# A change to a kernel

A Trainium2 kernel in raw Bass. Each change is traced through the code before it is run; then its result is given, and at the end why.

## The inputs

From the reference program:

~~~python
kernel_name = 'mk_adaln_d2_jaxref_r8_4f40ed'
~~~

The reference program's inputs, by name, type and shape:

~~~text
L0_attn_x: float32 [16, 512, 128]
L0_attn_w_attn: float32 [128, 384]
L0_attn_w_proj: float32 [128, 128]
L0_ffn_W_r: float32 [128, 128]
L0_ffn_W_k: float32 [128, 128]
L0_ffn_W_v: float32 [128, 128]
L0_ffn_mu_r: float32 [128]
L0_ffn_mu_k: float32 [128]
L0_c: float32 [16, 128]
L0_wmod: float32 [128, 768]
L1_attn_Wq: float32 [128, 128]
L1_attn_Wk: float32 [128, 128]
L1_attn_Wv: float32 [128, 128]
L1_attn_Wg: float32 [128, 128]
L1_attn_Wo: float32 [128, 128]
L1_attn_gn_w: float32 [128]
L1_attn_gn_b: float32 [128]
L1_ffn_Wqkv: float32 [384, 128]
L1_ffn_bqkv: float32 [384]
L1_ffn_Wo: float32 [128, 128]
L1_ffn_bo: float32 [128]
L1_ffn_g1: float32 [128]
L1_ffn_be1: float32 [128]
L1_ffn_g2: float32 [128]
L1_ffn_be2: float32 [128]
L1_ffn_Wg: float32 [8, 128]
L1_ffn_W1: float32 [8, 128, 512]
L1_ffn_b1: float32 [8, 512]
L1_ffn_W2: float32 [8, 512, 128]
L1_ffn_b2: float32 [8, 128]
L1_c: float32 [16, 128]
L1_wmod: float32 [128, 768]
~~~

## The kernel

This version passes the check below. Parts that the changes do not touch are left out, as marked.

~~~python
from contextlib import ExitStack
import concourse.bass as bass
from concourse import mybir
F32 = mybir.dt.float32
I32 = mybir.dt.int32
U32 = mybir.dt.uint32
ALU = mybir.AluOpType
ACT = mybir.ActivationFunctionType
AX = mybir.AxisListType
B, T, C = 16, 512, 128
P = 128
TPB = T // P
NT = B * TPB
H, D = 16, 8
# ... lines 15 to 17 left out
FH, FD = 4, 32
E, DF = 8, 512
FC = DF // P
SLOTS = 71
NEG = -1e30
ds = bass.ds
W_PROJT, W_RT, W_KT, W_Q1, W_K1, W_V1, W_G1, W_FQ, W_FK, W_FV, W_FO = range(11)
SA0, CA0, SB0, CB0, SA1, CA1 = range(6)
MU_R, MU_K, GN_W, GN_B, BQ, BK, BV, G1, BE1 = range(9)
# ... lines 27 to 30 left out
def prologue(nc, A, K):
    with ExitStack() as ctx:
        sb = lambda n, s, d=F32: ctx.enter_context(nc.sbuf_tensor(n, s, d))
        sem = lambda n: ctx.enter_context(nc.semaphore(n))
        ps = [ctx.enter_context(nc.psum_tensor(f"p0_{i}", [P, 512], F32)) for i in range(8)]
# ... lines 36 to 53 left out
        bo_ps, vrep, zset, stats = sem("bo_ps"), sem("vrep"), sem("zset"), sem("stats0")
# ... lines 55 to 66 left out
        with nc.Block() as block:
# ... lines 68 to 94 left out
            def _(act):
                for i, w in enumerate(raws[0:8]):
                    act.dma_start(raw[:, i, :], w).then_inc(s_w, 16)
                act.wait_ge(csT, 1)
                act.activation(sc[:, :], ps[0][:, 0:32], ACT.Silu).then_inc(silu_done, 1)
                for g in range(3):
                    n = min(4, 11 - 4 * g)
                    act.wait_ge(wt_ps, g + 1)
                    act.activation(K.W[:, 4 * g:4 * g + n, :].rearrange("p a b -> p (a b)"), ps[2 + g][:, 0:n * P],
                                   ACT.Copy).then_inc(wt_done, 1)
                act.wait_ge(wt_ps, 4)
                act.activation(K.wg8[:, :], ps[5][:, 0:E], ACT.Copy).then_inc(wt_done, 1)
                for g in range(12):
                    act.wait_ge(wg_ps, g + 1)
                    act.activation(K.wgate[:, g // 4, 4 * (g % 4):4 * (g % 4) + 4, :].rearrange("p a b -> p (a b)"),
                                   ps[6 + g % 2][:, :], ACT.Copy).then_inc(wg_done, 1)
            @block.tensor
            def _(pe):
# ... lines 113 to 117 left out
                for i, (l, k) in enumerate(kinds):
                    mm = pe.matmul(ps[1][:, 16 * i:16 * i + 16], wmod[l][:, k * P:(k + 1) * P],
# ... lines 120 to 125 left out
                for i in range(11):
                    o = ps[2 + i // 4][:, (i % 4) * P:(i % 4 + 1) * P]
                    if i == W_V1:
                        mm = pe.matmul(o, raw[:, i, :], K.cmat[:, :], start=True, stop=True)
                    else:
                        mm = pe.transpose(o, raw[:, i, :], K.ident[:, :])
                    if i % 4 == 3 or i == 10:
                        mm.then_inc(wt_ps, 1)
                pe.transpose(ps[5][:, 0:E], raw8[:, :], K.ident[0:E, 0:E]).then_inc(wt_ps, 1)
                pe.wait_ge(wt_done, 4)
                lhs = [K.W[:, W_PROJT, :], raw[:, 11, :], K.wo1[:, :]]
                for g in range(12):
# ... lines 138 to 140 left out
                    for j in range(4):
                        mm = pe.matmul(ps[6 + g % 2][:, j * P:(j + 1) * P], lhs[g // 4], diag[:, g % 2, j, :],
                                       start=True, stop=True)
                    mm.then_inc(wg_ps, 1)
                pe.wait_ge(vrep, 1)
                pe.matmul(ps[5][:, P:2 * P], bv_rep[:, :], K.W[:, W_FO, :], start=True, stop=True).then_inc(bo_ps, 1)
# ... lines 147 to 152 stand in the diff
            @block.vector
            def _(v):
                count = [0]
                def link(ins):
                    count[0] += 1
                    ins.then_inc(chain, 1)
                    v.wait_ge(chain, count[0])
                def clamp(out, x, tmp):
                    link(v.scalar_tensor_tensor(out=tmp[0], in0=x, scalar=-1.0, in1=x, op0=ALU.mult, op1=ALU.max))
                    link(v.tensor_scalar(tmp[1], x, 0.0, 2.0, ALU.is_ge, ALU.mult))
# ... lines 163 to 165 left out
                def x_stats(n):
                    if n % 16 == 0:
                        v.wait_ge(K.x_in[n // 16], 16)
                    tile_stats(v, K, K.X, n, stats)
# ... lines 170 to 193 left out
def finish_stats_vector(v, K, var_ready, std_ready, rstd_ready, part=0, n=slice(0, NT)):
    mean0, m20, mean1, m21 = (K.bn[:, n, i] for i in (1, 2, 4, 5))
    v.tensor_tensor(K.diff[:, n], mean0, mean1, ALU.subtract).then_inc(var_ready, 1)
    v.tensor_tensor(K.var[:, n], m20, m21, ALU.add).then_inc(var_ready, 1)
    v.wait_ge(var_ready, 5 * part + 2)
    v.scalar_tensor_tensor(out=K.std[:, n], in0=K.diff[:, n], scalar=P / 4.0, in1=K.diff[:, n],
                           op0=ALU.mult, op1=ALU.mult).then_inc(var_ready, 1)
    v.wait_ge(var_ready, 5 * part + 3)
    v.tensor_tensor(K.var[:, n], K.var[:, n], K.std[:, n], ALU.add).then_inc(var_ready, 1)
    v.tensor_tensor(K.diff[:, n], mean0, mean1, ALU.add).then_inc(var_ready, 1)
    v.wait_ge(std_ready, part + 1)
    v.reciprocal(K.rstd[:, n], K.std[:, n]).then_inc(rstd_ready, 1)
    v.wait_ge(rstd_ready, 2 * part + 1)
    v.wait_ge(var_ready, 5 * part + 5)
    v.scalar_tensor_tensor(out=K.nmr[:, n], in0=K.diff[:, n], scalar=-0.5, in1=K.rstd[:, n],
                           op0=ALU.mult, op1=ALU.mult).then_inc(rstd_ready, 1)
def finish_stats_scalar(act, K, var_ready, std_ready, rstd_ready, part=0, n=slice(0, NT)):
    act.wait_ge(var_ready, 5 * part + 4)
    act.activation(K.std[:, n], K.var[:, n], ACT.Sqrt, bias=K.eps[:, 0:1], scale=1.0 / P).then_inc(std_ready, 1)
    act.wait_ge(rstd_ready, 2 * part + 2)
def tile_stats(v, K, x, n, done):
    v.bn_stats(K.bn[:, ds(n, 1), :].rearrange("p a f -> p (a f)"), x[:, ds(n, 1), :].rearrange("p a f -> p (a f)"))\
     .then_inc(done, 1)
def attention(nc, A, K, layer):
# ... lines 218 to 221 left out
    with ExitStack() as ctx:
        sb = lambda n, s, d=F32: ctx.enter_context(nc.sbuf_tensor(f"a{layer}_{n}", s, d))
        sem = lambda n: ctx.enter_context(nc.semaphore(f"a{layer}_{n}"))
        pb = lambda n: ctx.enter_context(nc.psum_tensor(f"a{layer}_{n}", [P, 512], F32))
        pS = [pb(f"pS{c}") for c in range(3)]
        pR, pT, pQ, pI, pO = pb("pR"), pb("pT"), pb("pQ"), pb("pI"), pb("pO")
# ... lines 228 to 253 left out
        var_ready, std_ready, rstd_ready = sem("var"), sem("std"), sem("rstd")
        half_done, tab_in = sem("half_done"), sem("tab_in")
        xn_ready, xn_T, hT_ready = sem("xn_ready"), sem("xn_T"), sem("hT_ready")
        qkv_ps, v_ready, e_ready, qk_ready = sem("qkv_ps"), sem("v_ready"), sem("e_ready"), sem("qk_ready")
# ... lines 258 to 262 left out
        den_done, rec_done, y_ready, y_T, yT_ready = (sem("den_done"), sem("rec_done"), sem("y_ready"),
# ... lines 264 to 270 stand in the diff
        def tile(t, n):
            return t[:, ds(n, 1), :].rearrange("p a f -> p (a f)")
        def column(t, n):
            return t[:, ds(n, 1)]
# ... lines 275 to 282 left out
        def pe_transpose_x(pe, b):
            for t in range(TPB):
                pe.wait_ge(xn_ready, 4 * b + t + 1)
                if t == 0:
                    wait(pe, hT_ready if layer == 0 else gate_ready, b)
# ... lines 288 to 358 left out
        def pe_states(pe, b, t):
            n = 4 * b + t
            pe.wait_ge(kv_ready, n + 1)
            flat = kv[:, t % 2, :, :, :].rearrange("p h j i -> p (h j i)")
            for c, (h0, h1) in enumerate(heads):
                wait(pe, t_done, 3 * (n - 1) + c + 1)
                pe.matmul(pS[c][:, 0:(h1 - h0) * SC], K.utri[:, :], flat[:, h0 * SC:h1 * SC],
                          start=True, stop=True).then_inc(u_done, 1)
# ... lines 367 to 443 left out
        def vec_sum(v, b, t):
# ... lines 445 to 447 left out
            rows = D
            if t > 0:
                v.wait_ge(inter_ready, 3 * b + t)
                rows = D + 1
# ... lines 452 to 481 left out
        def vec_y(v, n, t):
            v.wait_ge(rec_done, n + 1)
            wait(v, y_T, n)
            v.tensor_tensor(y[:, :].rearrange("p (h j) -> p h j", h=H), nd[:, t % 2, :, 0:D],
                            rec.unsqueeze(2).to_broadcast([P, H, D]), ALU.mult).then_inc(y_ready, 1)
        def vec_residual(v, b, t):
            m = 4 * b + t
            v.wait_ge(proj_ps, m + 1)
            wait(v, x_done, m)
            x = tile(K.X, m)
            v.tensor_tensor(x, pO[:, 0:P], x, ALU.add).then_inc(x_done, 1)
# ... lines 493 to 495 left out
            act.activation(gate[:, half * T:(half + 1) * T], pT[:, :], ACT.Silu).then_inc(gate_ready, 1)
# ... lines 497 to 505 stand in the diff
                    pe_state_sum(pe, b, t)
                if not last:
                    pe_qkv(pe, b + 1, t)
                if near(b, t, -3):
                    pe_project(pe, *near(b, t, -3))
                if not last:
                    if layer == 1 and t == 1:
                        pe_gate(pe, b + 1)
                if near(b, t, -2):
                    pe_transpose_y(pe, *near(b, t, -2))
                if t < 3:
                    pe_transpose_q(pe, b, t + 1)
                if t == 3 and not last and not (isinstance(b, int) and b == B - 2):
                    pe_transpose_x(pe, b + 2)
        def act_batch(act, b, half, last=False, more=True):
# ... lines 521 to 542 left out
        def vec_batch(v, b, last=False):
            for t in range(TPB):
                before, out, done = near(b, t, -1), near(b, t, -3), near(b, t, -4)
# ... lines 546 to 567 left out
        def pool_batch(pool, b, half, last=False):
# ... lines 569 to 577 left out
        with nc.Block() as block:
            @block.tensor
            def _(pe):
                pe_transpose_x(pe, 0)
                for t in range(TPB):
# ... lines 583 to 592 stand in the diff
                pe_batch(pe, B - 1, last=True)
                pe_project(pe, B - 1, 1)
                pe_transpose_y(pe, B - 1, 2)
                pe_project(pe, B - 1, 2)
                pe_transpose_y(pe, B - 1, 3)
                pe_project(pe, B - 1, 3)
            @block.scalar
            def _(act):
                finish_stats_scalar(act, K, var_ready, std_ready, rstd_ready)
# ... lines 602 to 612 left out
                with act.Fori(0, B // 2 - 2) as i:
# ... lines 614 to 617 left out
                act_batch(act, B - 1, 1, last=True, more=False)
                if layer == 1:
                    act_square(act, B - 1, 3)
                act_yT(act, B - 1, 2)
# ... lines 622 to 627 stand in the diff
                finish_stats_vector(v, K, var_ready, std_ready, rstd_ready)
                for t in range(TPB):
                    vec_qk(v, 0, t, start=True)
                vec_batch(v, 0)
                with v.Fori(1, B - 1) as b:
                    vec_batch(v, b)
                vec_batch(v, B - 1, last=True)
                vec_sum(v, B - 1, 3)
                if layer == 1:
                    vec_var(v, NT - 1)
                vec_residual(v, B - 1, 1)
                if layer == 0:
                    vec_den(v, NT - 1, 3)
                vec_rec(v, NT - 1)
                vec_y(v, NT - 1, 3)
# ... lines 643 to 648 stand in the diff
            @block.gpsimd
            def _(pool):
                if layer == 1:
                    pool.tensor_tensor(K.gw[:, :], K.rows[:, 2, :], K.tab[:, 2, :], ALU.mult).then_inc(gw_ready, 1)
                    for t in range(3):
                        pool_rope(pool, 0, t)
                pool_kv(pool, 0, 0)
                pool_batch(pool, 0, 0)
                with pool.Fori(0, B // 2 - 1) as i:
                    pool_batch(pool, 2 * i + 1, 1)
                    pool_batch(pool, 2 * i + 2, 0)
                pool_batch(pool, B - 1, 1, last=True)
                if layer == 1:
                    for t in (1, 2, 3):
                        pool_gate(pool, B - 1, t, 1)
            @block.sync
            def _(sp):
                if layer == 0:
# ... lines 667 to 670 left out
                    for i, v in enumerate(("g1", "be1", "g2", "be2")):
                        sp.dma_start(K.rows[:, i, :], row(A["L1_ffn_" + v]).to_broadcast([P, P])).then_inc(tab_in, 16)
                    sp.dma_start(K.w1[:, :, 0:DF], A["L1_ffn_W1"].rearrange("e d f -> d e f")).then_inc(tab_in, 16)
                    sp.dma_start(K.w2[:, :, :, :], A["L1_ffn_W2"].rearrange("e (c p) f -> p e c f", p=P)).then_inc(tab_in, 16)
                    sp.dma_start(K.w1[:, :, DF + FC:], A["L1_ffn_b2"].rearrange("(a e) f -> a e f", a=1)
                                 .to_broadcast([P, E, P])).then_inc(tab_in, 16)
                    sp.wait_ge(tab_in, 10 * 16)
                if layer == 1:
                    sp.wait_ge(gw_ready, 1)
# ... lines 680 to 690 stand in the diff
        sb = lambda n, s, d=F32: ctx.enter_context(nc.sbuf_tensor(f"f_{n}", s, d))
        sem = lambda n: ctx.enter_context(nc.semaphore(f"f_{n}"))
        pb = lambda n: [ctx.enter_context(nc.psum_tensor(f"f_{n}{i}", [P, 512], F32)) for i in range(2)]
        pT, pK, pR, pV = pb("pT"), pb("pK"), pb("pR"), pb("pV")
        xn = sb("xn", [P, TPB, P])
        h = sb("h", [P, 2, T + 1])
        d, xr, xk, kr, ka, sg, vm = (sb(n, [P, 2, T]) for n in ("d", "xr", "xk", "kr", "ka", "sg", "vm"))
        var_ready, std_ready, rstd_ready = sem("var"), sem("std"), sem("rstd")
        xn_ready, xn_T, h_ready, col_zero = sem("xn_ready"), sem("xn_T"), sem("h_ready"), sem("col_zero")
        d_ready, xr_ready, xk_ready = sem("d_ready"), sem("xr_ready"), sem("xk_ready")
# ... lines 701 to 706 stand in the diff
                act.activation(xn[:, t, :], K.X[:, ds(4 * b + t, 1), :].rearrange("p a f -> p (a f)"), ACT.Identity,
                               bias=K.nmr[:, ds(4 * b + t, 1)], scale=K.rstd[:, ds(4 * b + t, 1)]).then_inc(xn_ready, 1)
        def act_h(act, b, p):
            act.wait_ge(xn_T, 4 * b + 4)
            wait(act, xr_ready, b - 1)
            act.activation(h[:, p, 1:T + 1], pT[p][:, :], ACT.Identity, bias=K.mod[:, SB0, ds(b, 1)],
                           scale=K.mod[:, CB0, ds(b, 1)]).then_inc(h_ready, 1)
        def pe_h(pe, b, p):
            for t in range(TPB):
# ... lines 716 to 718 left out
                pe.transpose(pT[p][:, t * P:(t + 1) * P], xn[:, t, :], K.ident[:, :]).then_inc(xn_T, 1)
# ... lines 720 to 731 left out
        def pe_kr(pe, b, p):
# ... lines 733 to 737 left out
            for t in range(TPB):
                mm = pe.matmul(pR[p][:, t * P:(t + 1) * P], xr[:, p, t * P:(t + 1) * P], K.W[:, W_RT, :],
# ... lines 740 to 749 left out
        def act_sigmoid(act, b, p):
            act.wait_ge(r_ps, b + 1)
            wait(act, vm_ready, b - 1)
            act.activation(sg[:, p, :], pR[p][:, :], ACT.Sigmoid).then_inc(sg_ready, 1)
        def pe_v(pe, b, p):
            pe.wait_ge(ka_ready, b + 1)
            wait(pe, vm_ready, b - 1)
            for t in range(TPB):
                mm = pe.matmul(pV[p][:, t * P:(t + 1) * P], ka[:, p, t * P:(t + 1) * P],
                               K.wgate[:, 1, ds(b, 1), :].rearrange("p a f -> p (a f)"), start=True, stop=True)
            mm.then_inc(v_ps, 1)
        def vec_gate(v, b, p):
            v.wait_ge(v_ps, b + 1)
            v.wait_ge(sg_ready, b + 1)
            wait(v, x_done, b)
            v.tensor_tensor(vm[:, p, :], pV[p][:, :], sg[:, p, :], ALU.mult).then_inc(vm_ready, 1)
        def vec_stats(v, b):
            for t in range(TPB):
                tile_stats(v, K, K.X, 4 * b + t, bn_done)
        def vec_residual(v, b, p):
# ... lines 770 to 775 stand in the diff
            if there(s - 1):
# ... lines 777 to 790 left out
        def vec_step(v, s, p):
# ... lines 792 to 798 left out
                vec_residual(v, s - 1, 1 - p)
# ... lines 800 to 808 stand in the diff
            for s in range(B - 4, B + 1):
                step(e, s, s % 2)
# ... lines 811 to 819 stand in the diff
                act_normalise(act, 0)
                act_h(act, 0, 0)
                act_normalise(act, 1)
                act_h(act, 1, 1)
                act_normalise(act, 2)
                run(act, act_step)
            @block.vector
# ... lines 827 to 843 stand in the diff
        sb = lambda n, s, d=F32: ctx.enter_context(nc.sbuf_tensor(f"m_{n}", s, d))
        sem = lambda n: ctx.enter_context(nc.semaphore(f"m_{n}"))
        pb = lambda n: ctx.enter_context(nc.psum_tensor(f"m_{n}", [P, 512], F32))
# ... lines 847 to 863 stand in the diff
        sum_ready, rc_ready, pn_ready, pc_ready = sem("sum_ready"), sem("rc_ready"), sem("pn_ready"), sem("pc_ready")
        o_ps, oT_ready, w_ps, u_ready, bn_done = sem("o_ps"), sem("oT_ready"), sem("w_ps"), sem("u_ready"), sem("bn_done")
        gb = sb("gb", [P, P])
# ... lines 867 to 883 stand in the diff
        chain, hot_ready, c_ps = sem("chain"), sem("hot_ready"), sem("c_ps")
# ... lines 885 to 889 left out
        def spare(at, n):
            return K.X[:, at:at + (n + P - 1) // P, :].rearrange("p a f -> p (a f)")[:, 0:n]
# ... lines 892 to 895 left out
        beyond = spare(48, SLOTS * E).rearrange("p (j e) -> p j e", e=E)
# ... lines 897 to 904 stand in the diff
                act.activation(xn[:, t, :], K.X[:, ds(4 * g + t, 1), :].rearrange("p a f -> p (a f)"), ACT.Identity,
                               bias=K.nmr[:, ds(4 * g + t, 1)], scale=K.rstd[:, ds(4 * g + t, 1)]).then_inc(xn_ready, 1)
        def pool_h(pool, g):
            pool.wait_ge(xn_ready, 4 * g + 4)
            wait(pool, h_ready, g)
            pool.tensor_tensor(h1[:, :, :], xn[:, :, :], over(K.tab[:, 1, :]), ALU.mult).then_inc(h1_ready, 1)
# ... lines 911 to 913 left out
            pool.tensor_tensor(h[:, :, :], h1[:, :, :], over(K.tab[:, 0, :]), ALU.add).then_inc(h_ready, 1)
        def pool_h3(pool, g):
            pool.wait_ge(h_ready, g + 1)
            pool.tensor_tensor(K.U[:, ds(4 * g, 4), :], h[:, :, :], over(K.bo[:, :]), ALU.add).then_inc(h3_ready, 1)
        def pool_xb(pool, g):
            pool.wait_ge(xn_ready, 4 * g + 4)
            x = K.X[:, ds(4 * g, 4), :]
            pool.tensor_tensor(x, x, over(gb[:, :]), ALU.add).then_inc(xb_ready, 1)
# ... lines 922 to 926 left out
        def pe_T(pe, g):
# ... lines 928 to 930 left out
            for t in range(4):
                mm = pe.transpose(pT[:, t * P:(t + 1) * P], h[:, t, :], K.ident[:, :])
# ... lines 933 to 943 left out
        def pe_v(pe, g):
            wait(pe, v_ready, g)
            for t in range(4):
                mm = pe.matmul(pv[:, t * P:(t + 1) * P], hT[:, t * P:(t + 1) * P], K.W[:, W_FV, :],
# ... lines 948 to 1010 left out
        def sp_ax(sp, g):
            sp.wait_ge(pc_ready, g + 1)
            wait(sp, o_ps, g - 1)
            for c in range(4):
                rows = slice(32 * c, 32 * c + 32)
                sp.dma_start(ax[rows, g % 2, c, :], pc[rows, g % 2, :, :].rearrange("p a s -> p (a s)"))\
                  .then_inc(ax_in[g % 2], 16)
        def pe_values(pe, g):
# ... lines 1019 to 1021 left out
            for t in range(4):
                for hd in range(FH):
                    at = t * P + 32 * hd
                    mm = pe.matmul(pO[32 * hd:32 * hd + 32, t * P:(t + 1) * P].rearrange("p (c s) -> p c s", c=4),
# ... lines 1026 to 1032 left out
        def pe_out(pe, g):
            pe.wait_ge(oT_ready, g + 1)
            wait(pe, u_ready, g)
            for t in range(4):
                mm = pe.matmul(pU[:, t * P:(t + 1) * P], oT[:, t * P:(t + 1) * P], K.W[:, W_FO, :],
                               start=True, stop=True)
            mm.then_inc(w_ps, 1)
        def vec_u(v, g):
# ... lines 1041 to 1044 left out
            v.tensor_tensor(u, pU[:, :], u, ALU.add).then_inc(u_ready, 1)
# ... lines 1046 to 1051 left out
        def pe_u(pe, g):
# ... lines 1053 to 1055 left out
            if g == 13:
                pe.wait_ge(kc_ready, G)
            for t in range(4):
                mm = pe.transpose(u_bank(g)[:, t * P:(t + 1) * P], K.U[:, 4 * g + t, :], K.ident[:, :])
            mm.then_inc(u_T, 1)
# ... lines 1061 to 1073 stand in the diff
            for t in range(4):
                mm = pe.matmul(bank[:, (at + t) * E:(at + t + 1) * E], uT[:, g % 2, t * P:(t + 1) * P], wgc[:, :],
                               start=True, stop=True)
            mm.then_inc(l_ps, 1)
        def act_yn(act, g):
            act.wait_ge(u_T, g + 1)
            for n in range(4 * g, 4 * g + 4):
# ... lines 1081 to 1087 stand in the diff
        def pe_step(pe, s):
            if there(s):
# ... lines 1090 to 1121 left out
        def vec_step(v, s):
# ... lines 1123 to 1144 left out
        def run(e, step, before={}):
            for s in range(-4, G):
                if s in before:
                    before[s]()
                step(e, s)
        with nc.Block() as block:
# ... lines 1151 to 1160 stand in the diff
                sp.dma_start(iota[:, :], A["k_iota"]).then_inc(tab_in, 16)
# ... lines 1162 to 1164 left out
                rows = A["ys"][1:1 + B * T, :].rearrange("(g n p) f -> g p n f", p=P, n=4)
                def sp_rows(sp, g):
                    sp.wait_ge(xb_ready, g + 1)
                    sp.dma_start(rows[g][:, :, P:2 * P], K.X[:, 4 * g:4 * g + 4, :]).then_inc(row_out, 16)
                def sp_step(sp, s):
                    if there(s + 2):
                        sp_kx(sp, s + 2)
                    if there(s - 1):
# ... lines 1173 to 1179 stand in the diff
                for g in range(G):
                    sp.wait_ge(yn_ready, 4 * g + 4)
                    sp.dma_start(rows[g][:, :, 0:P], K.U[:, 4 * g:4 * g + 4, :]).then_inc(y_out, 16)
                sp.wait_ge(row_out, 16 * G)
                sp.wait_ge(y_out, 16 * (G + 1))
# ... lines 1185 to 1200 stand in the diff
                pe_u(pe, G - 4)
# ... lines 1202 to 1221 left out
                for q in range(8):
                    pe.wait_ge(at_b_done, q + 1)
                    pe.wait_ge(at_a_done, q + 1)
                    for n in range(8 * q, 8 * q + 8):
                        mm = pe.matmul(pv[0:SLOTS, 0:P], K.X[:, 16 + n % 16, 0:SLOTS], K.X[:, n % 16, :],
# ... lines 1227 to 1231 left out
            def _(act):
                run(act, act_step, before={k: lambda part=part, lo=lo, hi=hi: finish_stats_scalar(
                    act, K, var_ready, std_ready, rstd_ready, part, slice(4 * lo, 4 * hi))
                    for part, (k, lo, hi) in enumerate(PARTS)})
                early, late = len(PARTS), len(PARTS) + 1
                act_o(act, G - 2)
                act_uT(act, G - 4)
                finish_stats_scalar(act, K, var_ready, std_ready, rstd_ready, early, slice(0, 4 * EARLY))
                act_uT(act, G - 3)
                act_o(act, G - 1)
                act_yn(act, 0)
                act_uT(act, G - 2)
                act_uT(act, G - 1)
                finish_stats_scalar(act, K, var_ready, std_ready, rstd_ready, late, slice(4 * EARLY, NT))
                for g in range(1, G):
                    act_yn(act, g)
            @block.vector
            def _(v):
                count = [0]
                def link(ins):
                    count[0] += 1
                    ins.then_inc(chain, 1)
# ... lines 1254 to 1281 stand in the diff
                vec_transpose(v, G - 1)
                vec_u(v, G - 3)
                vec_stats(v, G - 3)
                early, late = len(PARTS), len(PARTS) + 1
                v.wait_ge(xn_ready, NT)
                v.wait_ge(bn_done, 4 * EARLY)
                finish_stats_vector(v, K, var_ready, std_ready, rstd_ready, early, slice(0, 4 * EARLY))
# ... lines 1289 to 1340 left out
                for q in range(8):
                    n, at = slice(8 * q, 8 * q + 8), 8 * (q % 2)
# ... lines 1343 to 1369 left out
                link(v.tensor_tensor(rowf[:, :], at_batch[:, :], at_step[:, :], ALU.add))
# ... lines 1371 to 1378 stand in the diff
                run(pool, pool_step)
                pool.wait_ge(row_out, 16 * G)
                pool.memset(reset, 1.0).then_inc(reset_set, 1)
                pool.wait_ge(reset_set, 1)
                pool.memset(by_expert(reset)[:, :, 0:1], 0.0).then_inc(reset_set, 1)
def run_experts(nc, A, K, row, row_z, expert, out):
    ROWS = 18
    AHEAD = 13
    with ExitStack() as ctx:
        sb = lambda n, s, d=F32: ctx.enter_context(nc.sbuf_tensor(f"x_{n}", s, d))
        sem = lambda n: ctx.enter_context(nc.semaphore(f"x_{n}"))
        pb = lambda n: ctx.enter_context(nc.psum_tensor(f"x_{n}", [P, 512], F32))
        pT, pA, pB, pZ = ([pb(f"{n}{i}") for i in range(2)] for n in ("pT", "pA", "pB", "pZ"))
        yl, o = sb("yl", [P, ROWS, 3 * P]), sb("o", [P, 4, P])
        yT, w1, hT = sb("yT", [P, 2, P]), sb("w1", [P, 4, DF + FC + P]), sb("hT", [P, 2, DF])
# ... lines 1394 to 1512 left out
            def _(pool):
                for j in range(AHEAD):
                    pool_gather(pool, j)
                for j in range(SLOTS):
                    if j + AHEAD < SLOTS:
                        pool_gather(pool, j + AHEAD)
                    if j >= 5:
                        pool_scatter(pool, j - 5)
                for j in range(SLOTS - 5, SLOTS):
                    pool_scatter(pool, j)
                for s in range(4):
                    pool.wait_ge(z_out[s], 16 * ((SLOTS + 3 - s) // 4))
            @block.tensor
            def _(pe):
                pe_T(pe, 0)
                pe_T(pe, 1)
                pe_h(pe, 0)
                for j in range(SLOTS):
                    e = load_expert(pe, j)
                    if j + 2 < SLOTS:
                        pe_T(pe, j + 2)
                    if j + 1 < SLOTS:
                        pe_h(pe, j + 1)
                    pe_z(pe, j, e)
            @block.scalar
            def _(act):
                for j in range(3):
                    act_w1(act, j)
                act_yT(act, 0)
                act_yT(act, 1)
                act_h(act, 0)
                for j in range(SLOTS):
                    if j + 2 < SLOTS:
                        act_yT(act, j + 2)
                    if j + 1 < SLOTS:
                        act_h(act, j + 1)
                    if j + 3 < SLOTS:
                        act_w1(act, j + 3)
                    if j >= 4 and j % 4 == 0:
                        act_sd(act, j // 4 - 1)
                act_sd(act, (SLOTS - 1) // 4)
# ... lines 1554 to 1615 left out
def build(nc, A, out):
    K = Kept()
    with ExitStack() as ctx:
        sb = lambda n, s, d=F32: ctx.enter_context(nc.sbuf_tensor(n, s, d))
        sem = lambda n: ctx.enter_context(nc.semaphore(n))
        K.X = sb("X", [P, NT, P])
        K.bn, K.diff, K.var, K.std = sb("bn", [P, NT, 6]), sb("diff", [P, NT]), sb("var", [P, NT]), sb("std", [P, NT])
        K.rstd, K.nmr, K.eps = sb("rstd", [P, NT]), sb("nmr", [P, NT]), sb("eps", [P, 1])
        K.ident, K.utri = sb("ident", [P, P]), sb("utri", [P, P])
        K.W = sb("W", [P, 11, P])
# ... lines 1626 to 1631 stand in the diff
            sb2 = lambda n, s, d=F32: early.enter_context(nc.sbuf_tensor(n, s, d))
            K.wgate = sb2("wgate", [P, 3, B, P])
            K.wqkv0, K.wo1, K.cmat = sb2("wqkv0", [P, 3 * P]), sb2("wo1", [P, P]), sb2("cmat", [P, P])
            K.blk = sb2("blk", [P, H, 9])
            K.rope_c, K.rope_s = sb2("rope_c", [P, TPB, 2 * P]), sb2("rope_s", [P, TPB, 2 * P])
# ... lines 1637 to 1641 left out
        K.U = sb("U", [P, NT, P])
# ... lines 1643 to 1646 left out
def clear_semaphores(nc):
    released = sorted(nc.released_uncleared_semaphores)
    with nc.Block() as block:
        @block.gpsimd
        def _(pool):
            start = 0
            for i in range(1, len(released) + 1):
                if i == len(released) or released[i] != released[i - 1] + 1:
                    pool.sem_clear(range(released[start], released[i - 1] + 1))
                    start = i
def kernel(**inputs):
# ... lines 1658 to 1661 left out
    arrays, A = {}, {}
    for name in _INS:
        a = np.ascontiguousarray(inputs[name])
        arrays[f"in_{name}_dram"] = a
        A[name] = nc.dram_tensor(f"in_{name}_dram", a.shape, mybir.dt.from_np(a.dtype), kind="ExternalInput").ap()
    for name, a in constants().items():
        arrays[f"in_{name}_dram"] = a
        A[name] = nc.dram_tensor(f"in_{name}_dram", a.shape, mybir.dt.from_np(a.dtype), kind="ExternalInput").ap()
    A["xs"] = nc.dram_tensor("xs", (B * T, C), F32, kind="Internal").ap()
    A["ys"] = nc.dram_tensor("ys", (B * T + 1, 3 * C), F32, kind="Internal").ap()
# ... lines 1672 to 1675 left out
~~~

## The check

Each version is built for the chip and then run in the instruction-level simulator with its race detector on. The run must end, and the outputs must be finite and agree with the reference within bounds. A version can fail by a data race, a semaphore race, a deadlock, NaN or inf, wrong values, a read of memory that it has not written, or a refusal by the build. The simulator fills memory that was never written with NaN and refuses most reads of bytes that still belong to an earlier tile.

## Change 1, to the kernel above

~~~diff
--- before.py
+++ after.py
@@ -147,6 +147,8 @@
             @block.gpsimd
             def _(pool):
                 pool.memset(K.eps[:, :], EPS).then_inc(zset, 1)
+                pool.memset(K.kx[:, :, :, :], 0.0).then_inc(zset, 1)
+                pool.memset(K.ax[:, :, :, :], 0.0).then_inc(zset, 1)
                 pool.wait_ge(diag_vec, 1)
                 for g in range(1, 12, 2):
                     diagonals(pool, g, diag_pool)
@@ -264,7 +266,7 @@
                                                       sem("y_T"), sem("yT_ready"))
         aff_done, sq_done, var_done, sd_done = sem("aff_done"), sem("sq_done"), sem("var_done"), sem("sd_done")
         proj_ps, x_done, bn_done, x_out = sem("proj_ps"), sem("x_done"), sem("bn_done"), sem("x_out")
-        gw_ready, gw_out = sem("gw_ready"), sem("gw_out")
+        gw_ready, gw_out, x_back = sem("gw_ready"), sem("gw_out"), sem("x_back")
         YT = P + H * J
         yT_read = yT_ready if layer == 0 else aff_done
         qk_free = qk_ready if layer == 0 else rope_read
@@ -497,9 +499,10 @@
         def pe_gate(pe, b):
             pe.wait_ge(hT_ready, b + 1)
             pe.matmul(pT[:, :], K.W[:, W_G1, :], hT[:, :], start=True, stop=True).then_inc(gate_ps, 1)
-        def pe_batch(pe, b, last=False):
+        def pe_batch(pe, b, last=False, first=False):
             for t in range(TPB):
-                pe_states(pe, b, t)
+                if not (first and t == 0):
+                    pe_states(pe, b, t)
                 if t > 0:
                     pe_inter(pe, b, t)
                 if t < 3:
@@ -583,10 +586,11 @@
                     pe_qkv(pe, 0, t, start=True)
                 if layer == 1:
                     pe_gate(pe, 0)
+                pe_states(pe, 0, 0)
                 pe_transpose_x(pe, 1)
                 pe.wait_ge(v_ready, 4)
                 pe.wait_ge(qk_free, 4)
-                pe_batch(pe, 0)
+                pe_batch(pe, 0, first=True)
                 with pe.Fori(1, B - 2) as b:
                     pe_batch(pe, b)
                 pe_batch(pe, B - 2)
@@ -622,6 +626,8 @@
                 if layer == 1:
                     act_sd(act, B - 1, 3)
                 act_yT(act, B - 1, 3)
+                if layer == 1:
+                    finish_stats_scalar(act, K, var_ready, std_ready, rstd_ready, 1, slice(0, 8))
             @block.vector
             def _(v):
                 v.memset(vv[:, :, :, :], 1.0).then_inc(ones_set, 1)
@@ -643,6 +649,12 @@
                 for t in (2, 3):
                     vec_residual(v, B - 1, t)
                 v.wait_ge(x_done, NT)
+                if layer == 1:
+                    v.wait_ge(x_back, 4 * 16)
+                    for n in range(8):
+                        tile_stats(v, K, K.X, n, bn_done)
+                    v.wait_ge(bn_done, 8)
+                    finish_stats_vector(v, K, var_ready, std_ready, rstd_ready, 1, slice(0, 8))
                 if layer == 0:
                     for n in range(NT - 4, NT):
                         tile_stats(v, K, K.X, n, bn_done)
@@ -680,11 +692,21 @@
                     rows = A["ys"][1:1 + B * T, :].rearrange("(g n p) f -> g p n f", p=P, n=4)
                     for g in range(NT // 4):
                         sp.dma_start(rows[g][:, :, 2 * P:], K.gw[:, :].unsqueeze(1).to_broadcast([P, 4, P])).then_inc(gw_out, 16)
-                    with sp.Fori(0, B) as b:
+                    by_batch = A["xs"].rearrange("(t p b) f -> b p t f", p=P, t=TPB)
+                    by_group = A["xs"].rearrange("(g n p) f -> g p n f", p=P, n=4)
+                    with sp.Fori(0, B - 1) as b:
                         sp.wait_ge(x_done, 4 * b + 4)
-                        sp.dma_start(A["xs"].rearrange("(t p b) f -> b p t f", p=P, t=TPB)[ds(b, 1), :, :, :]
-                                     .rearrange("o p t f -> (o p) t f"), K.X[:, ds(4 * b, 4), :]).then_inc(x_out, 16)
-                    sp.wait_ge(x_out, 16 * B)
+                        sp.dma_start(by_batch[ds(b, 1), :, :, :].rearrange("o p t f -> (o p) t f"),
+                                     K.X[:, ds(4 * b, 4), :]).then_inc(x_out, 16)
+                    for t in range(TPB):
+                        sp.wait_ge(x_done, 4 * (B - 1) + t + 1)
+                        sp.dma_start(by_batch[B - 1, :, t, :], K.X[:, 4 * (B - 1) + t, :]).then_inc(x_out, 16)
+                        if t == 0:
+                            sp.wait_ge(x_out, 16 * B)
+                            for g in range(4):
+                                sp.dma_start(K.X[:, 4 * g:4 * g + 4, :], by_group[g]).then_inc(x_back, 16)
+                    sp.wait_ge(x_out, 16 * (B + 3))
+                    sp.wait_ge(x_back, 4 * 16)
                     sp.wait_ge(gw_out, 16 * (NT // 4))
 def token_shift_ffn(nc, A, K):
     with ExitStack() as ctx:
@@ -701,6 +723,12 @@
         k_ps, r_ps, v_ps = sem("k_ps"), sem("r_ps"), sem("v_ps")
         kr_ready, ka_ready, sg_ready, vm_ready = sem("kr_ready"), sem("ka_ready"), sem("sg_ready"), sem("vm_ready")
         x_done, bn_done, b2_done = sem("x_done"), sem("bn_done"), sem("b2_done")
+        mean, be1, b1_raw, wg1 = sb("mean", [P, P]), sb("be1", [P, P]), sb("b1_raw", [E * FC, P]), sb("wg1", [P, E])
+        b1_rows = sb("b1_rows", [P, 2, DF])
+        prep_in, prep_set, rows_ps, rows_ready, prep_ps, prep_done = (
+            sem("prep_in"), sem("prep_set"), sem("rows_ps"), sem("rows_ready"), sem("prep_ps"), sem("prep_done"))
+        cols_ps = (pK[1], pR[1])
+        b1_ps, wgc_ps, c8_ps = pV[0][:, 0:E * FC], pV[0][:, 32:32 + E], pV[0][:, 40:40 + E]
         def act_normalise(act, b):
             for t in range(TPB):
                 wait(act, xn_T, 4 * b - 3 + t)
@@ -770,6 +798,37 @@
             v.wait_ge(vm_ready, b + 1)
             x = K.X[:, ds(4 * b, 4), :].rearrange("p a f -> p (a f)")
             v.tensor_tensor(x, vm[:, p, :], x, ALU.add).then_inc(x_done, 1)
+        def pe_rows(pe):
+            pe.wait_ge(prep_set, 2)
+            for e in range(E):
+                at = 32 * (e % 4)
+                mm = pe.matmul(pV[e // 4][at:at + 32, :], be1[:, 0:32], K.w1[:, e, 0:DF], start=True, stop=True,
+                               skip_group_check=True)
+            mm.then_inc(rows_ps, 1)
+        def vec_rows(v):
+            v.wait_ge(rows_ps, 1)
+            for k in range(2):
+                v.tensor_copy(b1_rows[:, k, :], pV[k][:, :]).then_inc(rows_ready, 1)
+        def pe_columns(pe):
+            pe.wait_ge(rows_ready, 2)
+            for k in range(2):
+                for c in range(FC):
+                    pe.transpose(cols_ps[k][:, c * P:(c + 1) * P], b1_rows[:, k, c * P:(c + 1) * P], K.ident[:, :])
+            pe.wait_ge(prep_in, 2 * 16)
+            pe.transpose(b1_ps, b1_raw[:, :], K.ident[0:E * FC, 0:E * FC])
+            pe.matmul(wgc_ps, mean[:, :], wg1[:, :], start=True, stop=True)
+            pe.matmul(c8_ps, be1[:, :], K.wg8[:, :], start=True, stop=True).then_inc(prep_ps, 1)
+        def vec_columns(v):
+            v.wait_ge(prep_ps, 1)
+            b1 = K.w1[:, :, DF:DF + FC]
+            v.tensor_copy(b1, b1_ps.rearrange("p (e c) -> p e c", c=FC)).then_inc(prep_done, 1)
+            v.tensor_copy(K.wgc[:, :], wgc_ps).then_inc(prep_done, 1)
+            v.tensor_copy(K.c8[:, :], c8_ps).then_inc(prep_done, 1)
+            v.wait_ge(prep_done, 3)
+            for k in range(2):
+                v.tensor_tensor(b1[:, 4 * k:4 * k + 4, :],
+                                cols_ps[k][:, :].rearrange("p (c g r) -> p g c r", c=FC, r=32)[:, :, :, 0],
+                                b1[:, 4 * k:4 * k + 4, :], ALU.add).then_inc(prep_done, 1)
         def there(b):
             return not isinstance(b, int) or 0 <= b < B
         def pe_step(pe, s, p):
@@ -800,9 +859,11 @@
         def pool_step(pool, s, p):
             if there(s + 1):
                 pool_diff(pool, s + 1, 1 - p)
-        def run(e, step):
-            for s in (0, 1):
-                step(e, s, s % 2)
+        def run(e, step, between=None):
+            step(e, 0, 0)
+            if between:
+                between(e)
+            step(e, 1, 1)
             with e.Fori(1, B // 2 - 2) as i:
                 step(e, 2 * i, 0)
                 step(e, 2 * i + 1, 1)
@@ -811,9 +872,11 @@
         with nc.Block() as block:
             @block.tensor
             def _(pe):
+                pe_rows(pe)
                 pe_h(pe, 0, 0)
+                pe_columns(pe)
                 pe_h(pe, 1, 1)
-                run(pe, pe_step)
+                run(pe, pe_step, between=lambda pe: pe.wait_ge(prep_done, 5))
             @block.scalar
             def _(act):
                 finish_stats_scalar(act, K, var_ready, std_ready, rstd_ready)
@@ -827,17 +890,27 @@
             def _(v):
                 v.memset(h[:, :, 0:1], 0.0).then_inc(col_zero, 1)
                 finish_stats_vector(v, K, var_ready, std_ready, rstd_ready)
+                vec_rows(v)
                 vec_mix(v, 0, 0)
+                vec_columns(v)
                 run(v, vec_step)
                 v.wait_ge(x_done, B)
                 vec_stats(v, B - 1)
             @block.gpsimd
             def _(pool):
+                pool.tensor_copy(be1[:, :], K.cols[:, BE1:BE1 + 1].to_broadcast([P, P])).then_inc(prep_set, 1)
+                pool.tensor_scalar(wg1[:, :], K.wg8[:, :], K.cols[:, G1:G1 + 1], None, ALU.mult).then_inc(prep_set, 1)
+                b2 = K.w1[:, :, DF + FC:]
+                pool.wait_ge(rstd_ready, 2)
+                pool.tensor_tensor(b2, b2, K.rows[:, 1, :].unsqueeze(1).to_broadcast([P, E, P]), ALU.add).then_inc(b2_done, 1)
                 pool.wait_ge(col_zero, 1)
                 pool_diff(pool, 0, 0)
                 run(pool, pool_step)
-                b2 = K.w1[:, :, DF + FC:]
-                pool.tensor_tensor(b2, b2, K.rows[:, 1, :].unsqueeze(1).to_broadcast([P, E, P]), ALU.add).then_inc(b2_done, 1)
+            @block.sync
+            def _(sp):
+                sp.dma_start(mean[:, :], A["k_mean"]).then_inc(prep_in, 16)
+                sp.dma_start(b1_raw[:, :], A["L1_ffn_b1"].rearrange("e (c p) -> (e c) p", p=P)).then_inc(prep_in, 16)
+                sp.wait_ge(prep_in, 2 * 16)
 def attend_and_route(nc, A, K, row, row_z, expert):
     G = NT // 4
     with ExitStack() as ctx:
@@ -847,17 +920,17 @@
         pT, pq, pk, pv, pS, pO, pU, pL = (pb(n) for n in ("pT", "pq", "pk", "pv", "pS", "pO", "pU", "pL"))
         xn, h1, h = (sb(n, [P, 4, P]) for n in ("xn", "h1", "h"))
         hT, qT = sb("hT", [P, 4 * P]), sb("qT", [P, 2, 4 * P])
-        kc, kx = sb("kc", [P, 2, 4 * P]), sb("kx", [P, 2, FH, 4 * P])
+        kc, kx = sb("kc", [P, 2, 4 * P]), K.kx
         v_ = sb("v", [P, 4, 4, P])
         sm, s2, ex, pn = (sb(n, [P, 16, 32]) for n in ("sm", "s2", "ex", "pn"))
         mx, sm_sum, rc = sb("mx", [P, 16]), sb("sum", [P, 16]), sb("rc", [P, 16])
-        pc, ax = sb("pc", [P, 2, 16, 32]), sb("ax", [P, 2, 4, 4 * P])
+        pc, ax = sb("pc", [P, 2, 16, 32]), K.ax
         oT, uT = sb("oT", [P, 4 * P]), sb("uT", [P, 2, 4 * P])
         x_in = [sem(f"x_in{g}") for g in range(G)]
         stats, var_ready, std_ready, rstd_ready = sem("stats"), sem("var"), sem("std"), sem("rstd")
         xn_ready, h1_ready, h_ready, h3_ready = sem("xn_ready"), sem("h1_ready"), sem("h_ready"), sem("h3_ready")
         h_T, hT_ready, q_ps, k_ps, v_ps = sem("h_T"), sem("hT_ready"), sem("q_ps"), sem("k_ps"), sem("v_ps")
-        q_ready, kc_ready, v_ready, zeroed = sem("q_ready"), sem("kc_ready"), sem("v_ready"), sem("zeroed")
+        q_ready, kc_ready, v_ready = sem("q_ready"), sem("kc_ready"), sem("v_ready")
         kx_in, ax_in = [sem(f"kx_in{i}") for i in range(2)], [sem(f"ax_in{i}") for i in range(2)]
         s_ps, sm_ready, mx_ready, s2_ready, ex_ready = (sem("s_ps"), sem("sm_ready"), sem("mx_ready"),
                                                         sem("s2_ready"), sem("ex_ready"))
@@ -867,17 +940,14 @@
         gate_done, xb_ready, row_out = sem("gate_done"), sem("xb_ready"), sem("row_out")
         below, ones, iota, steps = (sb(n, [P, P]) for n in ("below", "ones", "iota", "steps"))
         tie, ids = sb("tie", [P, E]), sb("ids", [P, NT])
-        wg1, wgc, c8 = (sb(n, [P, E]) for n in ("wg1", "wgc", "c8"))
+        wgc, c8 = K.wgc, K.c8
         best, first, posf, b_of, a_of = (sb(n, [P, NT]) for n in ("best", "first", "posf", "b_of", "a_of"))
         fill, ends, base = (sb(n, [P, E]) for n in ("fill", "ends", "base"))
         fill_i, fill_t = sb("fill_i", [P, E], I32), sb("fill_t", [P, E], I32)
         place, place_b = sb("place", [P, NT], I32), sb("place_b", [P, NT], I32)
         expf, rowf = sb("expf", [P, SLOTS]), sb("rowf", [P, SLOTS])
         back, at_batch, at_step, at_tile = (sb(n, [P, SLOTS], I32) for n in ("back", "at_batch", "at_step", "at_tile"))
-        mean, be1 = uT[:, 1, 0:P], uT[:, 0, 0:P]
-        b1_raw = oT[0:E * FC, 0:P]
-        prep_in, prep_set, prep_ps, prep_done, scaled = (sem("prep_in"), sem("prep_set"), sem("prep_ps"),
-                                                         sem("prep_done"), sem("scaled"))
+        scaled = sem("scaled")
         tab_in = sem("tab_in")
         u_T, uT_ready, l_ps = sem("u_T"), sem("uT_ready"), sem("l_ps")
         yn_ready, y_out, reset_set = sem("yn_ready"), sem("y_out"), sem("reset_set")
@@ -897,8 +967,8 @@
         slot_rows = spare(57, P)
         flat = lambda t: t[:, :, :].rearrange("p a b -> p (a b)")
         over = lambda row: row.unsqueeze(1).to_broadcast([P, 4, P])
-        PARTS = [(-4, 0, 1), (-3, 1, 2), (-2, 2, 4), (-1, 4, 6), (1, 6, 10), (4, 10, 16)]
-        x_groups = {-4: [0], -3: [1], -2: [2, 3], -1: [4, 5], 0: [6, 7], 1: [8, 9], 2: [10, 11], 3: [12, 13], 4: [14, 15]}
+        PARTS = [(-3, 2, 4), (-2, 4, 6), (1, 6, 10), (4, 10, 16)]
+        x_groups = {-3: [2, 3], -2: [4, 5], -1: [6, 7], 0: [8], 1: [9], 2: [10, 11], 3: [12, 13], 4: [14, 15]}
         def act_xn(act, g):
             wait(act, h1_ready, g)
             for t in range(4):
@@ -1061,13 +1131,9 @@
         def act_uT(act, g):
             act.wait_ge(u_T, g + 1)
             wait(act, l_ps, g - 1)
-            if g < 2:
-                act.wait_ge(prep_done, 1)
             act.activation(uT[:, g % 2, :], u_bank(g)[:, :], ACT.Copy).then_inc(uT_ready, 1)
         def pe_logits(pe, g):
             pe.wait_ge(uT_ready, g + 1)
-            if g == 0:
-                pe.wait_ge(prep_done, 1)
             if g == EARLY:
                 pe.wait_ge(sm_ready, G)
             bank, at = (pL, 4 * g) if g < EARLY else (pS, 4 * (g - EARLY))
@@ -1081,7 +1147,6 @@
                 act.activation(K.U[:, n, :], K.U[:, n, :], ACT.Identity, bias=K.nmr[:, n:n + 1],
                                scale=K.rstd[:, n:n + 1]).then_inc(yn_ready, 1)
         def act_scale_w1(act, e):
-            act.wait_ge(prep_ps, 1)
             act.activation(K.w1[:, e, 0:DF], K.w1[:, e, 0:DF], ACT.Identity, scale=K.cols[:, G1:G1 + 1]).then_inc(scaled, 1)
         def there(g):
             return 0 <= g < G
@@ -1151,10 +1216,6 @@
             @block.sync
             def _(sp):
                 xs = A["xs"].rearrange("(g n p) f -> g p n f", p=P, n=4)
-                for g in range(4):
-                    sp.dma_start(K.X[:, 4 * g:4 * g + 4, :], xs[g]).then_inc(x_in[g], 16)
-                sp.dma_start(mean, A["k_mean"]).then_inc(prep_in, 16)
-                sp.dma_start(b1_raw, A["L1_ffn_b1"].rearrange("e (c p) -> (e c) p", p=P)).then_inc(prep_in, 16)
                 for g in range(4, G):
                     sp.dma_start(K.X[:, 4 * g:4 * g + 4, :], xs[g]).then_inc(x_in[g], 16)
                 sp.dma_start(below[:, :], A["k_below"]).then_inc(tab_in, 16)
@@ -1173,7 +1234,6 @@
                         sp_ax(sp, s - 1)
                     if there(s + 1):
                         sp_rows(sp, s + 1)
-                sp.wait_ge(zeroed, 2)
                 sp.dma_start(A["ys"][0:1, :], kx[0:1, 0, 1, 0:3 * P]).then_inc(y_out, 16)
                 run(sp, sp_step)
                 sp_ax(sp, G - 1)
@@ -1185,16 +1245,6 @@
                 sp.wait_ge(tab_in, 5 * 16)
             @block.tensor
             def _(pe):
-                pe.wait_ge(prep_in, 2 * 16)
-                pe.transpose(pL[:, 0:E * FC], b1_raw, K.ident[0:E * FC, 0:E * FC])
-                pe.wait_ge(prep_set, 2)
-                pe.matmul(pL[:, 32:32 + E], mean, wg1[:, :], start=True, stop=True)
-                pe.matmul(pL[:, 40:40 + E], be1, K.wg8[:, :], start=True, stop=True)
-                for e in range(E):
-                    for c in range(FC):
-                        at = 64 + E * (FC * e + c)
-                        mm = pe.matmul(pL[:, at:at + E], K.w1[:, e, c * P:(c + 1) * P], uT[:, 0, 0:E], start=True, stop=True)
-                mm.then_inc(prep_ps, 1)
                 run(pe, pe_step)
                 pe_values(pe, G - 2)
                 pe_logits(pe, G - 5)
@@ -1254,28 +1304,15 @@
                     v.wait_ge(chain, count[0])
                 def x_stats(k):
                     for g in x_groups.get(k, []):
-                        v.wait_ge(x_in[g], 16)
+                        if g >= 4:
+                            v.wait_ge(x_in[g], 16)
                         for n in range(4 * g, 4 * g + 4):
                             tile_stats(v, K, K.X, n, stats)
                     for part, (at, lo, hi) in enumerate(PARTS):
                         if at == k:
-                            v.wait_ge(stats, 4 * hi)
+                            v.wait_ge(stats, 4 * (hi - 2))
                             finish_stats_vector(v, K, var_ready, std_ready, rstd_ready, part, slice(4 * lo, 4 * hi))
-                v.tensor_copy(be1, K.cols[:, BE1:BE1 + 1].to_broadcast([P, P])).then_inc(prep_set, 1)
-                v.tensor_scalar(wg1[:, :], K.wg8[:, :], K.cols[:, G1:G1 + 1], None, ALU.mult).then_inc(prep_set, 1)
-                def prepared():
-                    v.wait_ge(prep_ps, 1)
-                    b1 = K.w1[:, :, DF:DF + FC]
-                    link(v.tensor_copy(b1, pL[:, 0:E * FC].rearrange("p (e c) -> p e c", c=FC)))
-                    link(v.tensor_copy(wgc[:, :], pL[:, 32:32 + E]))
-                    link(v.tensor_copy(c8[:, :], pL[:, 40:40 + E]))
-                    v.tensor_tensor(b1, pL[:, 64:64 + E * E * FC].rearrange("p (e c r) -> p e c r", c=FC, r=E)[:, :, :, 0], b1,
-                                    ALU.add).then_inc(prep_done, 1)
-                def before_step(k):
-                    x_stats(k)
-                    if k == -1:
-                        prepared()
-                run(v, vec_step, before={k: lambda k=k: before_step(k) for k in x_groups})
+                run(v, vec_step, before={k: lambda k=k: x_stats(k) for k in x_groups})
                 vec_total(v, G - 1)
                 vec_reciprocal(v, G - 1)
                 vec_probs(v, G - 1)
@@ -1371,8 +1408,6 @@
                 link(v.tensor_tensor(row_z[:, :], at_tile[:, :], rowf[:, :], ALU.add))
             @block.gpsimd
             def _(pool):
-                pool.memset(kx[:, :, :, :], 0.0).then_inc(zeroed, 1)
-                pool.memset(ax[:, :, :, :], 0.0).then_inc(zeroed, 1)
                 pool.tensor_tensor(gb[:, :], K.rows[:, 3, :], K.tab[:, 2, :], ALU.mult).then_inc(gate_done, 1)
                 pool.memset(ones[:, :], 1.0).then_inc(ones_set, 1)
                 pool.wait_ge(gate_done, 1)
@@ -1626,6 +1661,8 @@
         K.wg8, K.cols, K.mod, K.tab = sb("wg8", [P, E]), sb("cols", [P, 9]), sb("mod", [P, 6, B]), sb("tab", [P, 3, P])
         K.gw = sb("gw", [P, P])
         K.bo, K.rows, K.smask = sb("bo", [P, P]), sb("rows", [P, 4, P]), sb("smask", [P, 32])
+        K.kx, K.ax = sb("kx", [P, 2, FH, 4 * P]), sb("ax", [P, 2, 4, 4 * P])
+        K.wgc, K.c8 = sb("wgc", [P, E]), sb("c8", [P, E])
         K.w1, K.w2 = sb("w1", [P, E, DF + FC + P]), sb("w2", [P, E, FC, P])
         K.x_in = [sem(f"x_in{g}") for g in range(4)]
         with ExitStack() as early:
~~~

### Trace

1. Hunks in order.
- Prologue, Pool: memsets of `K.kx` and `K.ax`, each adding 1 to `zset`.
- Attention: `x_back`; `pe_states(pe, 0, 0)` moves ahead of `pe_transpose_x(pe, 1)`.
- Act and Vector tails, layer 1: statistics part 1 over tiles 0 to 7.
- Sync, layer 1: last batch stored tile by tile; groups 0 to 3 reloaded into `K.X`.
- `token_shift_ffn`: the b1, `wgc`, `c8` preparation arrives, on `pV`, `pK[1]`, `pR[1]`; the b2 add moves earlier; a sync block is added.
- `attend_and_route`: the preparation, `zeroed` and the loads of groups 0 to 3 go; `PARTS` and `x_groups` change.
- `build`: `K.kx`, `K.ax`, `K.wgc`, `K.c8`.

2. Space. Kept tensors, new ones included, come to 117,256 bytes per partition (X 32,768, w1 20,608, w2 16,384, kx and ax 32,768, W 5,632, the rest small). The early set adds wgate 24,576, ropes 8,192 and 3,136 more: 153,160. The visible FFN scratch is about 41 KB, giving about 194 KB. `run_experts` has K.U 32,768 and visible scratch 45,120: 195,144. The usable figure in the Trainium skill's SBUF page is about 208 KiB, or 212,992. Attention's scratch is left out, with nearly 60 KB available, so no total can be formed there.

3. Prologue zeros. The `K.eps` memset still comes first, so a wait of `zset` at 1 would still mean eps. No wait on `zset` is shown. Pool writes kx and ax once. The first shown readers or writers are in `attend_and_route`, several blocks later. Row 0 for `ys` reads `kx[0:1, 0, 1, ...]`, head 1 on partition 0. It leaves before `run(sp, sp_step)` on the same queue. If sp_kx fills head c only on rows 32c, as `sp_ax` slices its rows, that row stays zero; sp_kx itself is left out.

4. Early `pe_states(pe, 0, 0)`. It waits `kv_ready` at 1; `wait(pe, t_done, 3 * (n - 1) + c + 1)` has a negative or zero target for n=0 at c=0,1,2 (-2, -1, 0). Pool reaches `pool_kv(pool, 0, 0)` after, in layer 1, `pool_rope` for tiles 0 to 2. Those need projections of batch 0, all issued by `pe_qkv(pe, 0, t, start=True)` earlier on PE. Is there a cycle through Act, which might want batch 1's transposes first? Act's opening lines are left out; nothing shown makes one.
   A second question is banks. `pe.wait_ge(v_ready, 4)` and `qk_free` at 4 used to stand before this call, and they now follow it. If the starting projections used pS[0..2] for tiles 1 to 3, PE would overwrite banks still being read. pQ, pI, pO and pR are also four banks outside pS and pT. The lines of pe_qkv are left out, so this stays open. The call's skip is correct: `if not (first and t == 0)` removes only the (0, 0) call, so `u_done` counts are unchanged.

5. Layer 1 stores. `Fori(0, B - 1)` issues 15 DMAs, then t=0 of batch 15 makes 16. `sp.wait_ge(x_out, 16 * B)` is 256, the full total of all issued, so no partial completion can fill it. xs row is t·2048 + p·16 + b, so t=0 of all batches covers rows 0 to 2047, exactly groups 0 to 3. Reloading reads only finished rows. Later stores t=1..3 write rows from 2048 up, so DRAM ranges are disjoint. The final wait is 16·19 = 304, and 15 + 4 = 19 DMAs were issued.

6. Does the reload overwrite K.X tiles 0 to 15 still in use? They belong to batches 0 to 3. Their residuals precede `x_done` 61, their stores precede `x_out` 256, and Act's normalise reads precede the projections that lead to those residuals. Closed by `sp.wait_ge(x_out, 16 * B)`.

7. Layer 1 statistics. Vector waits `x_back` 64 (four DMAs), takes eight `bn_stats`, and waits `bn_done` at 8. Lines 546 to 567 are left out; the one use of `bn_done` shown in this function stands under `layer == 0`, and statistics in layer 1 would be useless before the reorder. Part 1: var_ready stands at 5, then 7, 8, 10; Act waits 9, std_ready 2, rstd_ready 3 and 4. Act issues its half after its last yT, whose consumers do not wait on Act afterwards. No cycle: Sync's reload needs only x_done 61.

8. FFN rows. Pool's first two instructions have no wait and give `prep_set` 2. Each matmul has a [128, 32] stationary and a 512-column moving operand, with output at partition 0, 32, 64 or 96, e=0..3 in pV[0], 4..7 in pV[1]. Each `start` clears only its own bank and quadrant under the skill's PSUM page, so the four do not disturb each other. The increment sits on the last matmul, and matmuls complete in order. w1 was loaded in layer 0 attention behind `tab_in` 160 and is not yet scaled.

9. Columns. `rows_ready` at 2 means both pV banks are drained before PE writes pV[0] again: b1 in 0:32, wgc 32:40, c8 40:48, disjoint, each opening with a clear and never accumulating. Transposed column 32·g + r of chunk c holds expert 4k+g; `"p (c g r) -> p g c r"` at r=0 gives [P, 4, 4], matching `b1[:, 4 * k:4 * k + 4, :]`. The value is the sum over d of w1·be1, as in the removed matmuls. Vector waits `prep_done` 3 before adding; each add has one PSUM input.

10. Order of waits. Vector: finish, vec_rows, vec_mix(0), vec_columns. PE: rows, h(0), columns, h(1). pe_columns needs vec_rows, which needs pe_rows: no cycle. vec_mix(0) needs act_h(0) and pool_diff(0), and Pool's new wait `rstd_ready` 2 is met by the finish ahead of vec_rows. In step 0 PE should use parity 0 of pK and pR, and pe_v for s-1 does not run (`if there(s - 1):`); the body's middle is left out. The first reuse of pK[1], pR[1], pV[0] is then in step 1, behind `prep_done` 5, which is 3 + 2 increments.

11. The b2 add touches `DF + FC:` of w1, Vector touches `DF:DF + FC`, PE reads below DF: disjoint. `K.cols` must hold columns 7 and 8 by now; its load is left out, but MU_R and MU_K from the same tensor serve this very stage.

12. `attend_and_route`. Groups counted in `stats` start at 2: k=-3 gives 8 tiles, wait 4·(4-2)=8; k=-2 gives 16, wait 16; k=1 has groups 2 to 9, wait 32; k=4 reaches 56, wait 56. Part numbers 0 to 3, then early 4 and late 5, keep the multiples of 5 right. Groups 0 and 1 take rstd and nmr from attention part 1. Groups 2 and 3 skip x_in, and their data arrived under `sp.wait_ge(x_back, 4 * 16)`. The removed producers `prep_*` and `zeroed` lose every wait shown. act_scale_w1 now runs a whole block after its old readers.

13. Weighing. No shown line produces a fault. The riskiest new access in view is the reload over K.X, closed by `sp.wait_ge(x_out, 16 * B)`. The open points are the starting banks behind the early `pe_states`, a possible data race, then attention's scratch space. The forecast is a pass, with that race as the main doubt.

Verdict before the run: it passes the check (chance of passing: 76 in 100).

### Result

The version passed the check. It also gave the right result on a Trainium2 chip.

## Why change 1 passed

A near version deadlocked:

~~~text
DeadlockException: Deadlock detected!
simulate(): machine quiescent with 36 timeline(s) still parked — deadlock:
  core 0 I-5589: parked on SemWait { wait: SyncWait { sync_type: semaphore, id: 111, ant_name: Some("m_kc_ready"), wait_mode: sem_ge_imm, wait_value: Some(1), wait_reg: None }, receive_overhead_ns: 0 }
  core 0 I-5851: parked on SemWait { wait: SyncWait { sync_type: semaphore, id: 116, ant_name: Some("m_hT_ready"), wait_mode: sem_ge_imm, wait_value: Some(1), wait_reg: None }, receive_overhead_ns: 29 }
[cut]
~~~

From that version to this one:

~~~diff
--- before.py
+++ after.py
@@ -1311,5 +1311,5 @@
                     for part, (at, lo, hi) in enumerate(PARTS):
                         if at == k:
-                            v.wait_ge(stats, 4 * hi)
+                            v.wait_ge(stats, 4 * (hi - 2))
                             finish_stats_vector(v, K, var_ready, std_ready, rstd_ready, part, slice(4 * lo, 4 * hi))
                 run(v, vec_step, before={k: lambda k=k: x_stats(k) for k in x_groups})
~~~

The easiest place to break is the count behind `v.wait_ge(stats, 4 * (hi - 2))`. Groups 0 and 1 no longer pass through `x_stats`: attention's tail takes their statistics, counted on its own `bn_done`, and `x_groups` now starts at group 2. So `stats` begins 8 tiles lower. At -3 Vector has issued groups 2 and 3, 8 increments, and waits for 8; at -2 it is 16 for 16, at 1 it is 32 for 32, at 4 it is 56 for 56.

The near version keeps `4 * hi`. At -3 Vector waits for 16 with only 8 issued, and the next `bn_stats` stand behind that wait on the same queue, so it cannot end. `finish_stats_vector` for part 0 is not reached, Act's matching half waits on `var_ready`, and normalising and projection stall. The message names two downstream waits, `m_kc_ready` and `m_hT_ready` at 1, and is cut before any `stats` wait; likely these are consequences. The rule comes from the code: a queue that waits for increments which it issues only later never gets them.

The trace in hindsight. The forecast was right. Step 12 decided it: it recounted `stats` at all four parts as 8, 16, 32 and 56, and the near run shows what the unshifted count does. 

Step 4 left the starting projections' banks open, with pe_qkv left out; the pass shows no race there in this build, and the chip gave the right result. Step 2 could form no total for attention; the build found room. Step 3 (sp_kx), step 7 (the consumers of Act's last yT and the omitted `bn_done` uses), step 10 (parity in step 0) and step 11 (the `K.cols` load) rested in part on left-out lines.

To carry over. When a change moves the first items of a counted loop into an earlier block, recount every wait on that loop's semaphore from the new start, above all a wait on the queue that also issues the increments.
